# Patch and text embedding, state-space mixing, and expert-routed feed-forward layers

A Trainium2 kernel in raw Bass, and a series of changes to it. Each change is traced through the code, then its result is given.

The kernel first runs nine patch steps in which pixels are loaded, transposed into `XT`, multiplied on the tensor engine and stored as embedding rows in `h_rows`, while GPSIMD copies the text rows and zeroes the padding rows there. A software pipeline over 30 groups of three 128-row tiles then applies the state-space mixer and the router, with `zs`, `xs`, `Bs` and `Cs` cut over the `arena` columns that held `XT` and `patch_WT`, and `h_in` and the other `ar.take` buffers cut from the columns after them. A routing stage builds one-hot matrices in nine trips of ten tiles, and a last loop gathers rows per expert slot, applies that expert and scatters the result. Each engine runs its own instruction stream, and only counted semaphores such as `emb_v`, `txt_copied`, `hot_i` and `hot_k` order one engine or DMA against another.

## The inputs

The reference program's inputs, by name, type and shape:

~~~text
x: float32 [16, 3, 224, 224]
txt: float32 [16, 512, 192]
L0_tok_W: float32 [192, 768]
L0_tok_b: float32 [192]
L0_attn_W_in: float32 [192, 902]
L0_attn_conv_w: float32 [512, 4]
L0_attn_conv_b: float32 [512]
L0_attn_dt_bias: float32 [6]
L0_attn_A_log: float32 [6]
L0_attn_D: float32 [6]
L0_attn_norm_w: float32 [384]
L0_attn_W_out: float32 [384, 192]
L0_ffn_Ws: float32 [192, 9]
L0_ffn_bs: float32 [9]
L0_ffn_W1: float32 [9, 192, 768]
L0_ffn_b1: float32 [9, 768]
L0_ffn_W2: float32 [9, 768, 192]
L0_ffn_b2: float32 [9, 192]
~~~

## The kernel

This version passes the check below. Parts that the changes do not touch are left out, as marked.

~~~python
import numpy as np
from contextlib import ExitStack
import concourse.bass as bass
from concourse import mybir
TIMES = 16
N_PATCH = 196
N_TEXT = 512
POSITIONS = N_PATCH + N_TEXT
D = 192
DK0 = 128
DK1 = D - DK0
P = 128
POS_TILE = P // TIMES
GT = 3
GROUPS = -(-POSITIONS // (POS_TILE * GT))
TILES = GROUPS * GT
TOKENS = POSITIONS * TIMES
ROWS = TILES * P
D_INNER = 384
HEADS = 6
HEADDIM = 64
D_STATE = 64
PIX = 768
EXPERTS = 9
D_FF = 768
FCH = D_FF // P
SLOT_TILES = TOKENS // P + EXPERTS
ROW_W = 2 * D + 1
EPS = 1e-5
LOG1P_TERMS = 7
X_SCALE = 2.0 ** 10
PK = 2 * D
E_ROWS = DK1 + 2
class Group:
    def __init__(self, j, r, cycle=2):
        self.j, self.r, self.cycle = j, r, cycle
        self.par = r % 2
    @property
    def n(self):
        return self.j * self.cycle + self.r
    def shift(self, d):
        q = self.r + d
        return Group(self.j + q // self.cycle, q % self.cycle, self.cycle)
def at_least(eng, sem, value):
    if isinstance(value, int) and value <= 0:
        return
    eng.wait_ge(sem, value)
def settle(eng, always):
    eng.sem_inc(always, 1)
class Chain:
    def __init__(self, eng, sem, n, per):
        self.eng, self.sem, self.n, self.per, self.k = eng, sem, n, per, 0
    def step(self, ins):
        self.k += 1
        ins.then_inc(self.sem, 1)
    def sync(self):
        at_least(self.eng, self.sem, self.n * self.per + self.k)
    def link(self, ins):
        self.step(ins)
        self.sync()
    def done(self):
        assert self.k == self.per, (self.k, self.per)
def build_kernel(nc, x, txt, tok_W, tok_b, W_in, conv_w, conv_b, dt_bias, A_log, D_skip, norm_w, W_out,
                 Ws, bs, W1, b1, W2, b2, out):
    f32, bf16, f16, i32 = mybir.dt.float32, mybir.dt.bfloat16, mybir.dt.float16, mybir.dt.int32
    ALU, ACT, AX = mybir.AluOpType, mybir.ActivationFunctionType, mybir.AxisListType
    h_rows = nc.dram_tensor("h_rows", (ROWS, D), f32).ap()
    ffn_rows = nc.dram_tensor("ffn_rows", (ROWS, ROW_W), f32).ap()
    b1_rows = nc.dram_tensor("b1_rows", (2, EXPERTS * D_FF), f16).ap()
    b2_rows = nc.dram_tensor("b2_rows", (2, EXPERTS * D), f16).ap()
    ctx = ExitStack()
    with ctx:
        def sb(name, shape, dt=f32):
            return ctx.enter_context(nc.sbuf_tensor(name, shape, dt))
        def sem(name):
            return ctx.enter_context(nc.semaphore(name))
        def sems(name, n):
            return [sem(f"{name}{i}") for i in range(n)]
# ... lines 79 to 98 left out
        PROJ = 2 * D_INNER + HEADS
        IN_W = PROJ + 2 * D_STATE
# ... lines 101 to 119 left out
        HALF = 8 * 224
        RB = 2 * 3 * 14
        ET = N_PATCH // 2
# ... lines 123 to 135 left out
        STAGE = 2 * D_FF + FCH * D
        ARENA = STAGE + 21260
        arena = sb("arena", [P, ARENA])
        stage = arena[:, 0:STAGE]
        XTW = RB * 14
        XT = [[arena[:, STAGE + (2 * r + u) * XTW:STAGE + (2 * r + u + 1) * XTW] for u in range(2)] for r in range(2)]
        patch_WT = arena[:, STAGE + 4 * XTW:STAGE + 4 * XTW + 6 * D].rearrange("p (c i d) -> p c i d", c=3, i=2)
        class Area:
            def __init__(self, at=0):
                self.at = at
            def take(self, size, parts=P):
                a = arena[0:parts, self.at:self.at + size]
                self.at += size
                assert self.at <= ARENA, self.at
                return a
        ar = Area(STAGE)
        k3 = lambda ap, w: ap.rearrange("p (k w) -> p k w", w=w)
        zs = [k3(ar.take(GT * D_INNER), D_INNER) for _ in range(2)]
        xs = [k3(ar.take(GT * D_INNER), D_INNER) for _ in range(2)]
        Bs = [ar.take(GT * P, D_STATE) for _ in range(2)]
        Cs = [ar.take(GT * P, D_STATE) for _ in range(2)]
        h_in = [k3(ar.take(GT * D), D) for _ in range(2)]
        xn32 = k3(ar.take(GT * D), D)
        xn_h = k3(ar.take(GT * D).bitcast(f16), PK)
        xAC = ar.take(GT * P).bitcast(f16).rearrange("p (a k t) -> p a k t", a=2, k=GT)
        xDD = ar.take(GT * P // 2).bitcast(f16).rearrange("p (k t) -> p k t", k=GT)
        xE = ar.take(GT * P // 2).bitcast(f16).rearrange("p (k t) -> p k t", k=GT)
        rows_flat = [ar.take(GT * ROW_W) for _ in range(2)]
        rows = [k3(r, ROW_W) for r in rows_flat]
        rows_h = [k3(r.bitcast(f16), 2 * ROW_W) for r in rows_flat]
        n32 = k3(ar.take(GT * D), D)
        nAC = ar.take(GT * P).bitcast(f16).rearrange("p (a k t) -> p a k t", a=2, k=GT)
        nD = ar.take(GT * P // 2).bitcast(f16).rearrange("p (k t) -> p k t", k=GT)
        nE = ar.take(GT * P // 2).bitcast(f16).rearrange("p (k t) -> p k t", k=GT)
        decay_in = ar.take(GT * HEADS * TIMES)
        decay = ar.take(GT * HEADS * TIMES)
        G_m = k3(ar.take(GT * P), P)
        M_all = ar.take(GT * HEADS * P).rearrange("p (k h t) -> p k h t", k=GT, h=HEADS)
        xD = k3(ar.take(GT * D_INNER), D_INNER)
        y = k3(ar.take(GT * D_INNER), D_INNER)
        yT = k3(ar.take(GT * D_INNER), D_INNER)
        sq = ar.take(D_INNER)
        st1 = ar.take(GT * 6)
        mv1 = ar.take(GT * 2)
# ... lines 180 to 189 left out
        SH = GT * HEADS
# ... lines 191 to 198 left out
        HOT = 10
# ... lines 200 to 208 left out
        SL = SLOT_TILES
# ... lines 210 to 230 left out
        ps = ctx.enter_context(nc.psum_tensor("ps", [P, 8, 512], f32))
# ... lines 232 to 297 left out
        nlo_done = sem("nlo_done")
        t3_mm = sem("t3_mm")
        t3_ev = sem("t3_ev")
        lg_mm = sem("lg_mm")
        lg_read = sem("lg_read")
        sm_exp = sem("sm_exp")
        sm_c = sem("sm_c")
        row_done = sem("row_done")
        st_rows = sems("st_rows", 2)
        rt_g = sem("rt_g")
        rt_v = sem("rt_v")
        rt_a = sem("rt_a")
        hot_i, hot_q = sem("hot_i"), sem("hot_q")
        hot_k = sem("hot_k")
        hot_p = sem("hot_p")
        rt_count = sem("rt_count")
        rt_slots = sem("rt_slots")
        rt_done = sem("rt_done")
        f_ids = sem("f_ids")
        f_oids = sem("f_oids")
        f_rows = sems("f_rows", 4)
        f_out = sems("f_out", 4)
        fx_mm = sem("fx_mm")
        fx_ev = sem("fx_ev")
        hid_mm = sem("hid_mm")
        gelu_done = sems("gelu_done", 2)
# ... lines 324 to 329 left out
        def pair(q):
            return 2 + 2 * (q % 2)
# ... lines 332 to 334 left out
        N_SMALL_LOADS = 21
        PREP_V = 17
        MX_FIRST, MX_V = 8, 13
        SC_ROUTER, SC_ALL = 18, 29
        DT_LINKS = 9 + LOG1P_TERMS - 1
        RT_COUNT, RT_SLOT = 16, 35
        SM_LINKS = 8
        WP_BANKS = ((0, 5), (5, 5), (10, 4))
        T2_BANK = (2, 3, 4)
        Y_BANK = (7, 6, 7)
        O_BANK, O_COL = (1, 1, 0), (0, D, 0)
        def pix_move(group, u, q, w0, nw_):
            src = ps[:, 1 + 3 * u + q, 0:nw_ * RB].rearrange("p (w r) -> p w r", r=RB)
            dst = XT[group.par][u].rearrange("p (r w) -> p w r", w=14)[:, w0:w0 + nw_]
            return dst, src
        def valid(group, total=GROUPS):
            n = group.n
            return not isinstance(n, int) or 0 <= n < total
        LOOP0, LOOP1 = 6, 28
        SLOT_LOOP0, SLOT_LOOP1 = 4, 92
        def pipeline(eng, step, first=-1, loop0=LOOP0, loop1=LOOP1, last=GROUPS + 3, cycle=2):
            for n in range(first, loop0):
                step(Group(n // cycle, n % cycle, cycle))
            with eng.Fori(loop0 // cycle, loop1 // cycle) as j:
                for r in range(cycle):
                    step(Group(j, r, cycle))
            for n in range(loop1, last):
                step(Group(n // cycle, n % cycle, cycle))
        def patch_pipeline(eng, step, between=None, later_on=None):
            step(Group(0, 0))
            step(Group(0, 1))
            if between:
                between()
            with eng.Fori(1, 3) as j:
                step(Group(j, 0))
                step(Group(j, 1))
            step(Group(3, 0))
            if later_on:
                later_on()
            step(Group(3, 1))
            step(Group(4, 0))
        SPLIT_AT = [0, 1, 2, 3, 4, 5, LOOP1, LOOP1 + 1, LOOP1 + 2]
        def split_of(group):
            return SPLIT_AT.index(group.n) if isinstance(group.n, int) and group.n in SPLIT_AT else None
        def slot_pipeline(eng, step):
            pipeline(eng, step, -2, SLOT_LOOP0, SLOT_LOOP1, SLOT_TILES + 1, 4)
        def slot_valid(group):
            return valid(group, SLOT_TILES)
        def form_M(eng, k):
            g = G_m[:, k, :].rearrange("p (n j) -> p n j", j=TIMES).unsqueeze(1).to_broadcast([P, HEADS, POS_TILE, TIMES])
            d = decay.rearrange("p (k h j) -> p k h j", k=GT, h=HEADS)[:, k].unsqueeze(2).to_broadcast([P, HEADS, POS_TILE, TIMES])
            return eng.tensor_tensor(M_all[:, k].rearrange("p h (n j) -> p h n j", j=TIMES), g, d, ALU.mult)
        @block.sync
        def _(sp):
            sp.dma_start(patch_W, tok_W.rearrange("(a p) k -> p a k", a=2)).then_inc(ld_pw, 16)
            sp.dma_start(pix[0], x_blocks[0:RB, 0:HALF]).then_inc(ld_pix[0], 16)
            sp.dma_start(pix[1], x_blocks[0:RB, HALF:2 * HALF]).then_inc(ld_pix[1], 16)
            def load_pix(group):
                for u in range(2):
                    row0 = group.n * RB
                    if not isinstance(row0, int):
                        row0 = sp.snap(row0)
                    at_least(sp, pix_cut, group.n * 2 + u - 1)
                    sp.dma_start(pix[u], x_blocks[bass.ds(row0, RB), u * HALF:(u + 1) * HALF]).then_inc(ld_pix[u], 16)
            def load_stage(e):
                one = lambda ap: ap[bass.ds(e, 1)].rearrange("a p f -> p (a f)") if len(ap.shape) == 3 else ap[bass.ds(e, 1)]
                sp.dma_start(stage[:, 0:D_FF], one(W1[:, 0:DK0, :])).then_inc(ld_stage, 16)
                for i in range(2):
                    sp.dma_start(stage[i * DK1:(i + 1) * DK1, D_FF:2 * D_FF], one(W1[:, DK0:D, :])).then_inc(ld_stage, 16)
                sp.dma_start(stage[:, 2 * D_FF:STAGE].rearrange("p (a c d) -> p a c d", a=1, d=D),
                             W2.rearrange("e (c p) d -> p e c d", p=P)[:, bass.ds(e, 1)]).then_inc(ld_stage, 16)
            load_stage(0)
            load_pix(Group(0, 1))
            def patch_step(s):
                nxt, prv = s.shift(2), s.shift(-1)
                if valid(nxt, 8):
                    load_pix(nxt)
                if valid(prv, 8):
                    for b in range(2):
                        entry = prv.n * 2 + b
                        if not isinstance(entry, int):
                            entry = sp.snap(entry)
                        at_least(sp, emb_v, 2 * prv.n + b + 1)
                        sp.dma_start(emb_rows[:, bass.ds(entry, 1)], hp[b].unsqueeze(1)).then_inc(st_emb[b], 16)
                e = s.shift(1).n
                if not isinstance(e, int):
                    e = sp.snap(e)
                at_least(sp, mx_done, s.n + 1)
                load_stage(e if not isinstance(e, int) or e < EXPERTS else 0)
            def load_rows(dst, group, s):
                row0 = group.n * (GT * P)
                if not isinstance(row0, int):
                    row0 = sp.snap(row0)
                return dst, row0, s
            def load_h(group):
                dst, row0, s = load_rows(h_in[group.par], group, ld_h)
                at_least(sp, x32_done, group.n - 1)
                sp.dma_start(dst, h_rows[bass.ds(row0, GT * P), :].rearrange("(k p) d -> p k d", p=P)).then_inc(ld_h[group.par], 16)
            def load_res(group):
                dst, row0, s = load_rows(rows[group.par][:, :, D:2 * D], group, ld_res)
                at_least(sp, st_rows[group.par], 16 * group.j)
                sp.dma_start(dst, h_rows[bass.ds(row0, GT * P), :].rearrange("(k p) d -> p k d", p=P)).then_inc(ld_res[group.par], 16)
            def store_rows(group):
                row0 = group.n * (GT * P)
                if not isinstance(row0, int):
                    row0 = sp.snap(row0)
                at_least(sp, row_done, group.n + 1)
                sp.dma_start(ffn_rows[bass.ds(row0, GT * P), :].rearrange("(k p) d -> p k d", p=P), rows[group.par]).then_inc(st_rows[group.par], 16)
            def step(group):
                if valid(group.shift(2)):
# ... lines 445 to 451 left out
                    if e + 1 < EXPERTS:
                        sp.wait_ge(cv_hi, e + 1)
                        sp.wait_ge(cv_lo, e + 1)
                        load_stage(e + 1)
                if e == 1:
                    sp.wait_ge(bias_v, 4)
                    for r, (one, two) in enumerate(((b1_hi, b2_hi), (b1_lo, b2_lo))):
                        sp.dma_start(b1_rows[r].rearrange("(p c) -> p c", c=B1C), one[:, :]).then_inc(st_b, 16)
                        sp.dma_start(b2_rows[r].rearrange("(p c) -> p c", c=B2R), two[:, :]).then_inc(st_b, 16)
                    sp.wait_ge(st_b, 64)
                    sp.dma_start(W1E[DK1:E_ROWS, :, :].rearrange("a e f -> a (e f)"), b1_rows).then_inc(ld_experts, 16)
                    sp.dma_start(b2h[:, :, :].rearrange("a e f -> a (e f)"), b2_rows).then_inc(ld_experts, 16)
            def first_rows():
                sp.wait_ge(txt_copied, 16)
                load_h(Group(0, 0))
            patch_pipeline(sp, patch_step, None, first_rows)
            sp.wait_ge(pad_zeroed, 16)
            sp.wait_ge(st_emb[0], 16 * 8)
            sp.wait_ge(st_emb[1], 16 * 8)
            pipeline(sp, step)
            for r in range(4):
                sp.wait_ge(f_out[r], 16 * ((SLOT_TILES - r + 3) // 4))
        @block.gpsimd
        def _(pool):
            pool.memset(zeros, 0.0).then_inc(prep_g, 1)
            pool.memset(ident[:, :], 0.0).then_inc(prep_g, 1)
            pool.wait_ge(prep_g, 2)
            pool.affine_select(out=ident[:, :], in_=ident[:, :], compare_op=ALU.not_equal, fill=1.0, base=0,
                               pattern=[[-1, P]], channel_multiplier=1).then_inc(prep_g, 1)
            pool.memset(later[:, :], 1.0).then_inc(prep_g, 1)
            pool.memset(causal[:, :], 1.0).then_inc(prep_g, 1)
            pool.memset(minus_half[:, :], -0.5).then_inc(prep_g, 1)
            pool.wait_ge(prep_g, 6)
            pool.tensor_copy(ident_h[:, :], ident[:, :]).then_inc(prep_g, 1)
            pool.dma_start(h_rows[TOKENS:ROWS, :].rearrange("(p a) d -> p (a d)", p=96),
                           zeros[0:96, :]).then_inc(pad_zeroed, 16)
            blocks = [[-TIMES, POS_TILE], [0, TIMES]]
            up_blocks = [[TIMES, POS_TILE], [0, TIMES]]
            pool.affine_select(out=later[:, :], in_=later[:, :], compare_op=ALU.is_gt, fill=0.0, base=0,
                               pattern=[[-1, P]], channel_multiplier=1).then_inc(prep_g, 1)
            pool.affine_select(out=causal[:, :], in_=causal[:, :], compare_op=ALU.is_ge, fill=0.0, base=0,
                               pattern=[[1, P]], channel_multiplier=-1).then_inc(prep_g, 1)
            pool.wait_ge(prep_g, 9)
            pool.affine_select(out=later[:, :], in_=later[:, :], compare_op=ALU.is_ge, fill=0.0, base=TIMES - 1,
                               pattern=up_blocks, channel_multiplier=-1).then_inc(prep_g, 1)
            pool.affine_select(out=causal[:, :], in_=causal[:, :], compare_op=ALU.is_ge, fill=0.0, base=0,
                               pattern=blocks, channel_multiplier=1).then_inc(prep_g, 1)
            pool.iota(iota9p9[:, :], [[1, EXPERTS]], base=9, channel_multiplier=0,
                      allow_small_or_imprecise_dtypes=True).then_inc(prep_g, 1)
            pool.wait_ge(ld_pix[1], 16 * 4)
            pool.dma_start(h_rows[0:N_TEXT * TIMES, :].rearrange("(n b) d -> n b d", b=TIMES),
                           txt.rearrange("b n d -> n b d")).then_inc(txt_copied, 16)
            RMAX = bass.bass_isa.ReduceOp.max
            pool.wait_ge(mx_v, MX_FIRST)
            pool.partition_all_reduce(magnitude_all[:, 0:2], magnitude[:, 0:2], P, RMAX).then_inc(sc_g, 1)
            def power(src, dst, sem_, group, scale, ready, count, times=1.0):
                ch = Chain(pool, sem_, group.n, 2 if dst is rsy else 4)
                at_least(pool, ready, count)
                settle(pool, settled_g)
                neg, shift, mean = {id(rs1): (neg1, shift1, mv1), id(rs2): (neg2, shift2, mv2), id(rsy): (None, None, None)}[id(dst)]
                tmp = {id(rs1): var1, id(rs2): var2, id(rsy): ms}[id(dst)]
                ch.link(pool.tensor_scalar(tmp, src, scale / times ** 2, EPS / times ** 2, ALU.mult, ALU.add))
                ch.step(pool.tensor_tensor(dst, tmp, minus_half[:, 0:GT], ALU.pow))
                if neg is not None:
                    ch.sync()
                    settle(pool, settled_g)
                    ch.link(pool.tensor_scalar(neg, dst, -1.0, None, ALU.mult))
                    ch.step(pool.tensor_tensor(shift, neg, mean.rearrange("p (k s) -> p s k", s=2)[:, 0, :], ALU.mult))
                ch.done()
            def lo_parts(dst, src):
                pool.tensor_tensor(dst[:, :, D:D + DK1], src[:, :, DK0:D], dst[:, :, DK0:D], ALU.subtract)
                return pool.tensor_tensor(dst[:, :, D + DK1:PK], src[:, :, 0:DK0], dst[:, :, 0:DK0], ALU.subtract)
            def step(group):
# ... lines 525 to 548 left out
                if valid(group):
                    at_least(pool, silu_done, 4 * group.n + 3)
                    at_least(pool, y1_done, 3 * group.n)
                    for k in range(GT):
                        ins = pool.tensor_tensor(
                            xD[:, k, :].rearrange("p (h e) -> p h e", h=HEADS),
                            xs[group.par][:, k, :].rearrange("p (h e) -> p h e", h=HEADS),
                            D_bc[:, :].unsqueeze(2).to_broadcast([P, HEADS, HEADDIM]), ALU.mult)
                    ins.then_inc(xD_done, 1)
                if isinstance(group.n, int) and group.n == -1:
                    pool.wait_ge(mx_v, MX_V)
                    pool.partition_all_reduce(magnitude_all[:, 2:4], magnitude[:, 2:4], P, RMAX).then_inc(sc_g, 1)
            pipeline(pool, step)
            pool.wait_ge(st_rows[0], 16 * (GROUPS // 2))
            pool.wait_ge(st_rows[1], 16 * (GROUPS // 2))
            pool.iota(iota_q, [[1, P]], base=0, channel_multiplier=0, allow_small_or_imprecise_dtypes=True).then_inc(rt_g, 1)
            pool.iota(iota_i, [[1, SL]], base=0, channel_multiplier=0, allow_small_or_imprecise_dtypes=True).then_inc(rt_g, 1)
            pool.iota(iota_i16, [[1, SL]], base=0, channel_multiplier=0, allow_small_or_imprecise_dtypes=True).then_inc(rt_g, 1)
            pool.iota(row_p1, [[1, 1]], base=1, channel_multiplier=1, allow_small_or_imprecise_dtypes=True).then_inc(rt_g, 1)
            pool.memset(earlier_rows[:, :], 1.0).then_inc(rt_g, 1)
            pool.wait_ge(rt_g, 5)
            pool.affine_select(out=earlier_rows[:, :], in_=earlier_rows[:, :], compare_op=ALU.is_gt, fill=0.0, base=0,
                               pattern=[[1, P]], channel_multiplier=-1).then_inc(rt_g, 1)
            with pool.Fori(0, TILES // HOT) as j:
                k0 = pool.snap(j * HOT)
                ks = bass.ds(k0, HOT)
                pool.wait_ge(hot_i, j + 1)
                pool.tensor_tensor(at_i[:, ks, 0, :], at_i[:, ks, 1, :], iota_i16[:, ks].unsqueeze(2).to_broadcast([P, HOT, SL]), ALU.mult).then_inc(hot_k, 1)
            pool.wait_ge(rt_done, 1)
            def gather(t):
                at_least(pool, mix_done, t.n - 3)
                settle(pool, settled_g)
                pool.tensor_copy(ids_in[:, t.r:t.r + 1], row_ids[:, bass.ds(t.n, 1)]).then_inc(f_ids, 1)
                pool.wait_ge(f_ids, t.n + 1)
                settle(pool, settled_g)
                pool.indirect_dma_start(tok_row[t.r], None, ffn_rows,
                                        bass.IndirectOffsetOnAxis(ap=ids_in[:, t.r:t.r + 1], axis=0),
                                        bounds_check=ROWS - 1, oob_is_err=False).then_inc(f_rows[t.r], 16)
            def scatter(t):
                at_least(pool, f_out[t.r], 16 * t.j)
                settle(pool, settled_g)
                pool.tensor_copy(ids_out[:, t.r:t.r + 1], out_ids[:, bass.ds(t.n, 1)]).then_inc(f_oids, 1)
                pool.wait_ge(f_oids, t.n + 1)
                pool.wait_ge(mix_done, t.n + 1)
                settle(pool, settled_g)
                pool.indirect_dma_start(out_rows, bass.IndirectOffsetOnAxis(ap=ids_out[:, t.r:t.r + 1], axis=0),
                                        mixed[t.par], None,
                                        bounds_check=TOKENS - 1, oob_is_err=False).then_inc(f_out[t.r], 16)
            def slot_step(t):
                if slot_valid(t.shift(2)):
                    gather(t.shift(2))
                if slot_valid(t.shift(-1)):
                    scatter(t.shift(-1))
            slot_pipeline(pool, slot_step)
        @block.scalar
        def _(act):
            act.dma_start(tok_b_bc[:, :], tok_b.rearrange("(a d) -> a d", a=1).to_broadcast([P, D])).then_inc(ld_tb, 16)
            act.dma_start(conv_bc, conv_w.rearrange("(a c) k -> a (c k)", a=1).to_broadcast([P, 2048])).then_inc(ld_w, 16)
            for dst, rows_ in ((Wa, W_in[0:DK0, :]), (Wb[0:DK1], W_in[DK0:D, :]), (Wb[DK1:P], W_in[DK0:D, :])):
                act.dma_start(dst[:, 0:768], rows_[:, 0:768]).then_inc(ld_w, 16)
# ... lines 609 to 613 left out
            act.dma_start(in_bias[:, 768:PROJ], dt_bias.rearrange("(a c) -> a c", a=1)).then_inc(ld_w, 16)
            act.dma_start(small_in[:, 0:6], A_log.rearrange("(a c) -> a c", a=1).to_broadcast([P, 6])).then_inc(ld_w, 16)
            act.dma_start(D_bc[:, :], D_skip.rearrange("(a c) -> a c", a=1).to_broadcast([P, 6])).then_inc(ld_w, 16)
            act.dma_start(Wo[:, :, :], W_out.rearrange("(c p) d -> p c d", p=P)).then_inc(ld_w, 16)
            act.dma_start(ws_in[:, 0:EXPERTS], Ws[0:DK0, :]).then_inc(ld_w, 16)
# ... lines 619 to 624 left out
            def between():
                act.wait_ge(ld_w, 16 * N_SMALL_LOADS)
                act.activation(neg_A[:, :], small_in[:, 0:6], ACT.Exp).then_inc(prep_a, 1)
            def later_on():
                act.wait_ge(bias_v, 2)
                for r in range(2):
                    act.dma_start(WiE[DK1 + r:DK1 + r + 1, :], in_bias_h[:, r, :]).then_inc(ld_w, 16)
                    act.dma_start(WsE[DK1 + r:DK1 + r + 1, :], bs_h[:, r * EXPERTS:(r + 1) * EXPERTS]).then_inc(ld_w, 16)
            def patch_step(s):
                if valid(s, 8):
                    for u in range(2):
                        act.wait_ge(pix_T, s.n * 2 + u + 1)
                        at_least(act, emb_mm, 2 * (s.n - 1))
                        for q in (0, 1):
                            last = act.activation(*pix_move(s, u, q, *WP_BANKS[q]), ACT.Copy)
                        last.then_inc(pix_ev_a, 1)
            patch_pipeline(act, patch_step, between, later_on)
            def step(group):
                nxt, prv, pp, p3 = group.shift(1), group.shift(-1), group.shift(-2), group.shift(-3)
                par = group.par
                def tanh(q):
# ... lines 646 to 653 left out
                    if q < 3:
                        act.activation(zs[par][:, q, :], ps[:, b, 0:384], ACT.Tanh, scale=inv_in[:, 0:1])
                        act.activation(xs[par][:, q, :], ps[:, b + 1, 0:384], ACT.Tanh, scale=inv_in[:, 0:1]).then_inc(th_done, 1)
                    else:
                        act.activation(Bs[par], ps[0:D_STATE, b, 0:384], ACT.Tanh, scale=inv_in[0:D_STATE, 0:1])
                        act.activation(Cs[par], ps[0:D_STATE, b + 1, 0:384], ACT.Tanh, scale=inv_in[0:D_STATE, 0:1]).then_inc(th_done, 1)
                def square(k):
                    if not valid(prv):
                        return
                    at_least(act, y2_done, 3 * prv.n + k + 1)
                    if k == 0:
                        at_least(act, rsy_c, 2 * prv.n)
                    at_least(act, sq_done, 3 * prv.n + k)
                    act.activation(sq, y[:, k, :], ACT.Square, accum_out=ssq[:, k:k + 1]).then_inc(sq_done, 1)
                def move_y(k):
                    if not valid(prv):
                        return
                    if k == 0:
                        at_least(act, o_mm, 3 * prv.n)
                    at_least(act, t2_mm, 3 * prv.n + k + 1)
                    act.activation(yT[:, k, :], ps[:, T2_BANK[k], 0:384], ACT.Copy).then_inc(t2_ev, 1)
                def move_split(AC, DD, E, sem_):
                    act.activation(AC, ps[:, 0, 0:384].bitcast(f16).rearrange("p (a k t) -> p a k t", a=2, k=GT), ACT.Copy).then_inc(sem_, 1)
                    src = ps[:, 1, 0:192].bitcast(f16).rearrange("p (k t) -> p k t", k=GT)
                    act.activation(DD, src, ACT.Copy).then_inc(sem_, 1)
                    act.activation(E[0:DK1], src[0:DK1], ACT.Copy).then_inc(sem_, 1)
# ... lines 680 to 684 left out
                if valid(prv):
                    at_least(act, L_mm, prv.n + 1)
                    at_least(act, M_v, prv.n)
                    at_least(act, M_g, 2 * prv.n)
                    act.activation(decay, ps[:, 6, 0:GT * HEADS * TIMES], ACT.Exp).then_inc(E_done, 1)
                tanh(1)
                square(0)
# ... lines 692 to 734 left out
            with act.Fori(0, TILES // HOT) as j:
                k0 = act.snap(j * HOT)
                ks = bass.ds(k0, HOT)
                act.wait_ge(hot_k, j + 1)
                act.activation(at_i[:, ks, 1, :], at_i[:, ks, 1, :], ACT.Identity, scale=row_p1).then_inc(hot_p, 1)
            act.wait_ge(rt_slots, 1)
            act.activation(sums, ps[:, 0, 0:2 * SL], ACT.Copy).then_inc(rt_a, 1)
            def slot_step(t):
                if slot_valid(t):
                    at_least(act, hid_mm, t.n + 1)
                    for i, bank in enumerate((3, 1)):
                        at_least(act, lo_done[i], t.n)
                        act.activation(g32[i].rearrange("p (b f) -> p b f", b=2), ps[:, bank:bank + 2, 0:384], ACT.Gelu, scale=inv_h[:, 0:1]).then_inc(gelu_done[i], 1)
                        at_least(act, gelu_done[i], t.n + 1)
                        at_least(act, two_mm, t.n - 1)
                        act.activation(g_hi[i][t.par], g32[i], ACT.Identity, scale=g_scale[:, 0:1]).then_inc(hi_done[i], 1)
            slot_pipeline(act, slot_step)
        @block.vector
        def _(dve):
            def cut(group):
                for u in range(2):
                    at_least(dve, ld_pix[u], 16 * (group.n + 1))
                    at_least(dve, pix_T, 2 * group.n + u - 1)
                    dve.tensor_copy(pix_by_patch[u].rearrange("p (w i j) -> p w i j", i=8, j=16),
                                    pix[u].rearrange("p (i w j) -> p w i j", i=8, j=16)).then_inc(pix_cut, 1)
                    if not isinstance(group.n, int) or group.n > 0:
                        move_pixels(group.shift(-1), u)
            def move_pixels(group, u):
                at_least(dve, pix_T, group.n * 2 + u + 1)
                at_least(dve, emb_mm, 2 * (group.n - 1))
                dve.tensor_copy(*pix_move(group, u, 2, *WP_BANKS[2])).then_inc(pix_ev_v, 1)
# ... lines 766 to 771 left out
            def set_scales(cols, links):
                c = Chain(dve, sc_v, 0, 0)
                c.k = links
                c.link(dve.tensor_scalar(magnitude_all[:, cols], magnitude_all[:, cols], 2.0 ** -20, 2.0 ** 60, ALU.max, ALU.min))
                c.link(dve.tensor_scalar(bits[:, cols].bitcast(i32), magnitude_all[:, cols].bitcast(i32), 0x7f800000, None, ALU.bitwise_and))
                c.step(dve.tensor_scalar(scale[:, cols].bitcast(i32), bits[:, cols].bitcast(i32), -1.0, float(268 << 23), ALU.mult, ALU.add))
                c.link(dve.tensor_scalar(inverse[:, cols], bits[:, cols], 2.0 ** -14, None, ALU.mult))
                return c
# ... lines 780 to 798 left out
                def largest(dst, src):
                    return dve.tensor_reduce(dst, src, AX.X, ALU.max, apply_absolute_value=True)
# ... lines 801 to 811 left out
            def split_small():
                dve.wait_ge(sc_g, 1)
                sc = set_scales(slice(0, 2), 0)
                s0, s1 = scale[:, 0:1], scale[:, 1:2]
# ... lines 816 to 828 left out
                assert sc.k == SC_ROUTER, sc.k
            def patch_step(s):
                nxt, prv = s.shift(1), s.shift(-1)
                if valid(nxt, 8):
# ... lines 833 to 836 left out
                if valid(prv, 8):
                    if not valid(prv.shift(-1)):
                        dve.wait_ge(ld_tb, 16)
                    for b in range(2):
                        at_least(dve, emb_mm, 2 * prv.n + b + 1)
                        at_least(dve, st_emb[b], 16 * prv.n)
                        dve.tensor_tensor(hp[b], ps[0:ET, 7 * b, 0:2 * D].rearrange("p (f d) -> p f d", f=2),
                                          tok_b_bc[0:ET, :].unsqueeze(1).to_broadcast([ET, 2, D]), ALU.add).then_inc(emb_v, 1)
                at_least(dve, ld_stage, 64 * (s.n + 1))
                dve.tensor_reduce(sizes[:, bass.ds(s.n, 1)], stage[:, 0:2 * D_FF], AX.X, ALU.max, apply_absolute_value=True)
                dve.tensor_reduce(sizes2[:, bass.ds(s.n, 1)], stage[:, 2 * D_FF:STAGE], AX.X, ALU.max, apply_absolute_value=True).then_inc(mx_done, 1)
            patch_pipeline(dve, patch_step, between, split_small)
            dve.memset(xE[DK1:E_ROWS], X_SCALE)
            dve.memset(nE[DK1:E_ROWS], X_SCALE).then_inc(prep_v, 1)
            def expert_scales():
# ... lines 852 to 861 left out
                assert mx.k == MX_V, mx.k
                dve.wait_ge(sc_g, 2)
                sc = set_scales(slice(2, 4), SC_ROUTER)
                sc.step(dve.tensor_scalar(inv_h[:, :], inverse[:, 2:3], 1.0 / X_SCALE, None, ALU.mult))
# ... lines 866 to 875 left out
            def step(group):
# ... lines 877 to 881 left out
                def silu(q):
# ... lines 883 to 886 left out
                    if q < 3:
# ... lines 888 to 891 left out
                        dve.scalar_tensor_tensor(zs[par][:, q, :], zs[par][:, q, :], 1.0, ps[:, b, 0:384], ALU.add, ALU.mult)
                        dve.scalar_tensor_tensor(xs[par][:, q, :], xs[par][:, q, :], 1.0, ps[:, b + 1, 0:384], ALU.add, ALU.mult).then_inc(silu_done, 1)
                    else:
                        dve.scalar_tensor_tensor(Bs[par], Bs[par], 1.0, ps[0:D_STATE, b, 0:384], ALU.add, ALU.mult)
                        dve.scalar_tensor_tensor(Cs[par], Cs[par], 1.0, ps[0:D_STATE, b + 1, 0:384], ALU.add, ALU.mult).then_inc(silu_done, 1)
                def y_tile(k):
                    if not valid(prv):
                        return
                    at_least(dve, y_mm, 3 * prv.n + k + 1)
                    if k == 0:
                        at_least(dve, xD_done, prv.n + 1)
                        at_least(dve, t2_mm, 3 * prv.n)
                        at_least(dve, sq_done, 3 * prv.n)
                    dve.tensor_tensor(y[:, k, :], ps[:, Y_BANK[k], 0:384], xD[:, k, :], ALU.add).then_inc(y1_done, 1)
                    at_least(dve, y1_done, 3 * prv.n + k + 1)
                    dve.scalar_tensor_tensor(y[:, k, :], y[:, k, :], inv_in2[:, 0:1], zs[prv.par][:, k, :], ALU.mult, ALU.mult).then_inc(y2_done, 1)
                def statistics(ch, st, mv, src):
                    for k in range(GT):
                        ch.step(dve.bn_stats(st[:, 6 * k:6 * k + 6], src[:, k]))
                    ch.sync()
                    settle(dve, settled_v)
                    for k in range(GT):
                        ch.step(dve.bn_aggr(mv[:, 2 * k:2 * k + 2], st[:, 6 * k:6 * k + 6]))
                    ch.done()
                silu(0)
                silu(1)
                if valid(prv):
                    at_least(dve, E_done, prv.n + 1)
                    dve.tensor_tensor(decay.rearrange("p (s j) -> p s j", j=TIMES), decay.rearrange("p (s j) -> p s j", j=TIMES),
                                      dts.unsqueeze(2).to_broadcast([P, SH, TIMES]), ALU.mult).then_inc(dec_done, 1)
                    at_least(dve, dec_done, prv.n + 1)
                    at_least(dve, Gm_done, prv.n + 1)
# ... lines 924 to 1010 left out
                if dt_on:
# ... lines 1012 to 1022 left out
                    dve.tensor_tensor(decay_in.rearrange("p (s j) -> p s j", j=TIMES),
                                      a_.unsqueeze(2).to_broadcast([P, SH, TIMES]),
                                      causal16[:, :].unsqueeze(1).to_broadcast([P, SH, TIMES]), ALU.mult).then_inc(dec_in_done, 1)
                if valid(group):
                    at_least(dve, G_mm, group.n + 1)
                    at_least(dve, M_v, group.n)
                    at_least(dve, M_g, 2 * group.n)
                    dve.tensor_tensor(G_m, ps[:, 7, 0:384].rearrange("p (k t) -> p k t", k=GT),
                                      causal_s[:, :].unsqueeze(1).to_broadcast([P, GT, P]), ALU.mult).then_inc(Gm_done, 1)
                if isinstance(group.n, int) and group.n == -1:
                    expert_scales()
# ... lines 1034 to 1077 left out
            rc.link(dve.tensor_scalar(ints[2], ints[0], 7, None, ALU.logical_shift_right))
            rc.step(dve.tensor_copy(slot_q, ints[1]))
            rc.link(dve.tensor_copy(slot_i, ints[2]))
            assert rc.k == RT_SLOT, rc.k
            dve.wait_ge(rt_g, 6)
            with dve.Fori(0, TILES // HOT) as j:
                k0 = dve.snap(j * HOT)
                ks = bass.ds(k0, HOT)
                dve.tensor_tensor(at_i[:, ks, 1, :], iota_i16.unsqueeze(1).to_broadcast([P, HOT, SL]),
                                  slot_i[:, ks].unsqueeze(2).to_broadcast([P, HOT, SL]), ALU.is_equal).then_inc(hot_i, 1)
                dve.tensor_tensor(at_q[:, ks, :], iota_q.unsqueeze(1).to_broadcast([P, HOT, P]),
                                  slot_q[:, ks].unsqueeze(2).to_broadcast([P, HOT, P]), ALU.is_equal).then_inc(hot_q, 1)
            rc.link(dve.tensor_tensor(past, iota_i.unsqueeze(2).to_broadcast([P, SL, EXPERTS]),
                                      tile_end.unsqueeze(1).to_broadcast([P, SL, EXPERTS]), ALU.is_ge))
            rc.link(dve.tensor_reduce(expert_f, past, AX.X, ALU.add))
            rc.link(dve.tensor_scalar(expert_f, expert_f, float(EXPERTS - 1), None, ALU.min))
            rc.link(dve.tensor_copy(expert_ids, expert_f))
            dve.wait_ge(rt_a, 1)
            rc.link(dve.tensor_scalar(empty, sums[:, SL:2 * SL], 0.5, float(ROWS), ALU.is_lt, ALU.mult))
            rc.link(dve.scalar_tensor_tensor(row_f, sums[:, 0:SL], float(P), sums[:, SL:2 * SL], ALU.mult, ALU.add))
            rc.link(dve.scalar_tensor_tensor(row_f, row_f, -1.0, empty, ALU.add, ALU.add))
            rc.link(dve.tensor_copy(row_ids, row_f))
            rc.link(dve.tensor_scalar(row_tmp, row_ids, TIMES - 1, None, ALU.bitwise_and))
            rc.link(dve.tensor_copy(time_f, row_tmp))
            rc.link(dve.tensor_scalar(row_tmp, row_ids, 4, None, ALU.logical_shift_right))
            rc.link(dve.tensor_copy(row_f, row_tmp))
            rc.step(dve.tensor_scalar(empty, row_f, N_TEXT - 0.5, -float(POSITIONS), ALU.is_gt, ALU.mult))
            rc.link(dve.tensor_scalar(sums[:, 0:SL], row_f, POSITIONS - 0.5, float(POSITIONS), ALU.is_gt, ALU.mult))
            rc.link(dve.scalar_tensor_tensor(empty, empty, float(N_PATCH), sums[:, 0:SL], ALU.add, ALU.add))
            rc.link(dve.tensor_tensor(row_f, row_f, empty, ALU.add))
# ... lines 1108 to 1142 left out
        def _(pe):
# ... lines 1144 to 1150 left out
            last.then_inc(prep_pe, 1)
            def patch_step(s):
                prv = s.shift(-1)
                if valid(s, 8):
# ... lines 1155 to 1180 left out
            def step(group):
                nxt, prv, pp, p3 = group.shift(1), group.shift(-1), group.shift(-2), group.shift(-3)
                par = group.par
                def split_T(src, sem_):
                    AC, DD = ps[:, 0, :].bitcast(f16), ps[:, 1, :].bitcast(f16)
                    for k in range(GT):
                        nc.tensor.transpose(AC[:, k * P:(k + 1) * P], src[:, k, 0:DK0], ident_h[:, :])
                        nc.tensor.transpose(AC[:, (GT + k) * P:(GT + k + 1) * P], src[:, k, D + DK1:PK], ident_h[:, :])
                        last = nc.tensor.transpose(DD[:, k * P:(k + 1) * P], src[:, k, DK0:D + DK1], ident_h[:, :])
                    last.then_inc(sem_, 1)
# ... lines 1191 to 1227 left out
                if valid(prv):
                    at_least(pe, dec_in_done, prv.n + 1)
                    if valid(pp):
                        at_least(pe, y1_done, 3 * pp.n + 2)
                    nc.tensor.matmul(ps[:, 6, 0:GT * HEADS * TIMES], later[:, :], decay_in, start=True, stop=True).then_inc(L_mm, 1)
                proj(group, 1)
                if valid(pp) or valid(p3):
# ... lines 1235 to 1297 left out
            def add_tiles(j, first=False, last=False):
                pe.wait_ge(hot_q, j + 1)
                pe.wait_ge(hot_k, j + 1)
                pe.wait_ge(hot_p, j + 1)
                for i in range(HOT):
                    k = j * HOT + i
                    ins = nc.tensor.matmul(ps[:, 0, 0:2 * SL], at_q[:, bass.ds(k, 1), :], at_i[:, bass.ds(k, 1), :, :],
                                           start=first and i == 0, stop=last and i == HOT - 1)
                return ins
            add_tiles(0, first=True)
            with pe.Fori(1, TILES // HOT - 1) as j:
                add_tiles(j)
            add_tiles(TILES // HOT - 1, last=True).then_inc(rt_slots, 1)
            pe.wait_ge(ld_experts, 16 * 2)
            pe.wait_ge(cv_hi, EXPERTS)
            pe.wait_ge(cv_lo, EXPERTS)
            pe.wait_ge(rt_done, 2)
            def load_expert(t):
                return pe.value_load(expert_ids[0:1, bass.ds(t.n, 1)], min_val=0, max_val=EXPERTS - 1)
            def slot_step(t):
                nxt, prv = t.shift(1), t.shift(-1)
                if slot_valid(t):
                    e = load_expert(t)
                    at_least(pe, fx_ev, t.n + 1)
                    T = fT[t.par]
# ... lines 1323 to 1356 left out
_INS = ['x', 'txt', 'L0_tok_W', 'L0_tok_b', 'L0_attn_W_in', 'L0_attn_conv_w', 'L0_attn_conv_b', 'L0_attn_dt_bias',
        'L0_attn_A_log', 'L0_attn_D', 'L0_attn_norm_w', 'L0_attn_W_out', 'L0_ffn_Ws', 'L0_ffn_bs', 'L0_ffn_W1',
        'L0_ffn_b1', 'L0_ffn_W2', 'L0_ffn_b2']
_OUTS = [((TIMES, POSITIONS, D), 'float32')]
def kernel(**inputs):
# ... lines 1362 to 1367 left out
    for name in _INS:
        a = _np.ascontiguousarray(inputs[name])
        arrays[f"in_{name}_dram"] = a
        args.append(nc.dram_tensor(f"in_{name}_dram", a.shape, _mybir.dt.from_np(a.dtype), kind="ExternalInput").ap())
    for i, (shape, dtype) in enumerate(_OUTS):
        dt = _mybir.dt.from_np(_np.dtype(dtype))
        args.append(nc.dram_tensor(f"out_{i}_dram", shape, dt, kind="ExternalOutput").ap())
# ... lines 1375 to 1378 left out
~~~

## The check

Each version is built for the chip and then run in the instruction-level simulator with its race detector on. The run must end, and the outputs must be finite and agree with the reference within bounds. A version can fail by a data race (a PSUM bank conflict among them), a semaphore race, a deadlock, NaN or inf, wrong values, a read of memory that it has not written, or a refusal by the build. The simulator fills memory that was never written with NaN and refuses most reads of bytes that still belong to an earlier tile.

## Change 1, to the kernel above

~~~diff
--- before.py
+++ after.py
@@ -27,7 +27,7 @@
 SLOT_TILES = TOKENS // P + EXPERTS
 ROW_W = 2 * D + 1
 EPS = 1e-5
-LOG1P_TERMS = 7
+LOG1P_TERMS = 8
 X_SCALE = 2.0 ** 10
 PK = 2 * D
 E_ROWS = DK1 + 2
@@ -150,16 +150,16 @@
                 return a
         ar = Area(STAGE)
         k3 = lambda ap, w: ap.rearrange("p (k w) -> p k w", w=w)
-        zs = [k3(ar.take(GT * D_INNER), D_INNER) for _ in range(2)]
-        xs = [k3(ar.take(GT * D_INNER), D_INNER) for _ in range(2)]
-        Bs = [ar.take(GT * P, D_STATE) for _ in range(2)]
-        Cs = [ar.take(GT * P, D_STATE) for _ in range(2)]
         h_in = [k3(ar.take(GT * D), D) for _ in range(2)]
         xn32 = k3(ar.take(GT * D), D)
         xn_h = k3(ar.take(GT * D).bitcast(f16), PK)
         xAC = ar.take(GT * P).bitcast(f16).rearrange("p (a k t) -> p a k t", a=2, k=GT)
         xDD = ar.take(GT * P // 2).bitcast(f16).rearrange("p (k t) -> p k t", k=GT)
         xE = ar.take(GT * P // 2).bitcast(f16).rearrange("p (k t) -> p k t", k=GT)
+        zs = [k3(ar.take(GT * D_INNER), D_INNER) for _ in range(2)]
+        xs = [k3(ar.take(GT * D_INNER), D_INNER) for _ in range(2)]
+        Bs = [ar.take(GT * P, D_STATE) for _ in range(2)]
+        Cs = [ar.take(GT * P, D_STATE) for _ in range(2)]
         rows_flat = [ar.take(GT * ROW_W) for _ in range(2)]
         rows = [k3(r, ROW_W) for r in rows_flat]
         rows_h = [k3(r.bitcast(f16), 2 * ROW_W) for r in rows_flat]
@@ -307,8 +307,7 @@
         rt_g = sem("rt_g")
         rt_v = sem("rt_v")
         rt_a = sem("rt_a")
-        hot_i, hot_q = sem("hot_i"), sem("hot_q")
-        hot_k = sem("hot_k")
+        hot_i, hot_q, hot_k = sem("hot_i"), sem("hot_q"), sem("hot_k")
         hot_p = sem("hot_p")
         rt_count = sem("rt_count")
         rt_slots = sem("rt_slots")
@@ -498,7 +497,7 @@
                                pattern=blocks, channel_multiplier=1).then_inc(prep_g, 1)
             pool.iota(iota9p9[:, :], [[1, EXPERTS]], base=9, channel_multiplier=0,
                       allow_small_or_imprecise_dtypes=True).then_inc(prep_g, 1)
-            pool.wait_ge(ld_pix[1], 16 * 4)
+            pool.wait_ge(ld_pix[1], 16 * 3)
             pool.dma_start(h_rows[0:N_TEXT * TIMES, :].rearrange("(n b) d -> n b d", b=TIMES),
                            txt.rearrange("b n d -> n b d")).then_inc(txt_copied, 16)
             RMAX = bass.bass_isa.ReduceOp.max
@@ -569,11 +568,6 @@
             pool.wait_ge(rt_g, 5)
             pool.affine_select(out=earlier_rows[:, :], in_=earlier_rows[:, :], compare_op=ALU.is_gt, fill=0.0, base=0,
                                pattern=[[1, P]], channel_multiplier=-1).then_inc(rt_g, 1)
-            with pool.Fori(0, TILES // HOT) as j:
-                k0 = pool.snap(j * HOT)
-                ks = bass.ds(k0, HOT)
-                pool.wait_ge(hot_i, j + 1)
-                pool.tensor_tensor(at_i[:, ks, 0, :], at_i[:, ks, 1, :], iota_i16[:, ks].unsqueeze(2).to_broadcast([P, HOT, SL]), ALU.mult).then_inc(hot_k, 1)
             pool.wait_ge(rt_done, 1)
             def gather(t):
                 at_least(pool, mix_done, t.n - 3)
@@ -1087,6 +1081,8 @@
                                   slot_i[:, ks].unsqueeze(2).to_broadcast([P, HOT, SL]), ALU.is_equal).then_inc(hot_i, 1)
                 dve.tensor_tensor(at_q[:, ks, :], iota_q.unsqueeze(1).to_broadcast([P, HOT, P]),
                                   slot_q[:, ks].unsqueeze(2).to_broadcast([P, HOT, P]), ALU.is_equal).then_inc(hot_q, 1)
+                dve.wait_ge(hot_i, j + 1)
+                dve.tensor_tensor(at_i[:, ks, 0, :], at_i[:, ks, 1, :], iota_i16[:, ks].unsqueeze(2).to_broadcast([P, HOT, SL]), ALU.mult).then_inc(hot_k, 1)
             rc.link(dve.tensor_tensor(past, iota_i.unsqueeze(2).to_broadcast([P, SL, EXPERTS]),
                                       tile_end.unsqueeze(1).to_broadcast([P, SL, EXPERTS]), ALU.is_ge))
             rc.link(dve.tensor_reduce(expert_f, past, AX.X, ALU.add))
~~~

The change puts `h_in` and the `xn`/`x` split buffers ahead of `zs`, `xs`, `Bs` and `Cs` in `arena`, adds a log term, lowers a `ld_pix[1]` wait and moves the `hot_k` product to the vector engine. Two things are to be checked: whether the `hot_k` product runs between the `hot_i` comparison and the `hot_p` scaling, and whether `first_rows` loads `h_in[0]` over no `XT` bytes still in use.

The vector loop raises `hot_i` on the comparison that fills `at_i[:, ks, 1, :]`, waits for it with `dve.wait_ge(hot_i, j + 1)`, and raises `hot_k` on the product. The scaling begins after `act.wait_ge(hot_k, j + 1)`, and `dve.wait_ge(rt_g, 6)` covers `iota_i16`. Over nine trips the product stands between the two.

Counted from `STAGE`, `XT` fills columns 0 to 4703 in four buffers of 1176, and `h_in[0]` now takes columns 0 to 575, inside `XT[0][0]`. `first_rows` runs after patch step 6. That step waited for `emb_v` at 2 * 5 + 2 = 12, whose additions had waited for `emb_mm` at 12: the matmuls of groups 0 to 5.

Group 6 has `par` 0, so its matmuls read `XT[0][0]`. The sync engine first learns of their end through `emb_v` in step 7. In `load_h`, `at_least(sp, x32_done, group.n - 1)` receives -1 and returns, and `txt_copied` counts only the text copy. The load therefore overwrites pixels that the tensor engine may still be reading, a data race on `arena`.

Verdict: it fails with a data race.

Result: the version failed with a data race.

~~~text
RaceCondition: Single-core race (core 0)
WRITE(arena) without proper synchronization with prior op READ(arena) which is PE instruction #381, but this WRITE is only synchronized with PE instructions through #352. The current op is SDMA packets on HWDGE queue of SP (qSPDynamicHW) engines 0,1,2,3,4,5,6,7,8,9,10,11,12,13,14,15 (#61 on engine 0).
Prior Instruction I-4996 :  PE Matmult wait:S[emb_v]>=11 out=[dt.float32@ps_set:[[4096, 98], [1, 192]]] in=[dt.float32@arena_set+7392:[[23948, 128], [1, 192]], dt.float32@arena_set+2688:[[23948, 128], [1, 98]]] start_tensor_calc=True stop_tensor_calc=False tile_size=(128, 128) tile_position=(0, 0) 
[cut]
~~~

## Change 2, to the kernel above

~~~diff
--- before.py
+++ after.py
@@ -421,6 +421,11 @@
                     e = sp.snap(e)
                 at_least(sp, mx_done, s.n + 1)
                 load_stage(e if not isinstance(e, int) or e < EXPERTS else 0)
+            patch_pipeline(sp, patch_step)
+            sp.wait_ge(pad_zeroed, 16)
+            sp.wait_ge(st_emb[0], 16 * 8)
+            sp.wait_ge(st_emb[1], 16 * 8)
+            sp.wait_ge(txt_copied, 16)
             def load_rows(dst, group, s):
                 row0 = group.n * (GT * P)
                 if not isinstance(row0, int):
@@ -461,13 +466,7 @@
                     sp.wait_ge(st_b, 64)
                     sp.dma_start(W1E[DK1:E_ROWS, :, :].rearrange("a e f -> a (e f)"), b1_rows).then_inc(ld_experts, 16)
                     sp.dma_start(b2h[:, :, :].rearrange("a e f -> a (e f)"), b2_rows).then_inc(ld_experts, 16)
-            def first_rows():
-                sp.wait_ge(txt_copied, 16)
-                load_h(Group(0, 0))
-            patch_pipeline(sp, patch_step, None, first_rows)
-            sp.wait_ge(pad_zeroed, 16)
-            sp.wait_ge(st_emb[0], 16 * 8)
-            sp.wait_ge(st_emb[1], 16 * 8)
+            load_h(Group(0, 0))
             pipeline(sp, step)
             for r in range(4):
                 sp.wait_ge(f_out[r], 16 * ((SLOT_TILES - r + 3) // 4))
~~~

The change runs the sync engine's whole `patch_pipeline` and its waits, with `txt_copied` now last, before `load_h(Group(0, 0))`, which `first_rows` formerly issued inside that pipeline. Two things are to be checked: whether no engine needs `ld_h` for group 0 to finish work that the remaining patch steps wait on, and whether every `h_rows` row that `load_h` reads is still written before the load is issued.

The sync engine's `patch_step` waits on `pix_cut`, `emb_v` and `mx_done`. The vector lines that raise them stand behind `ld_pix`, `pix_T`, `emb_mm`, `st_emb` and `ld_stage`: pixels, patch matmuls, embedding stores and staged weights. Before steps 7 and 8 the vector engine also waits for `sc_g` at 1 in `split_small`, which GPSIMD raises ahead of its `pipeline`, having issued the text copy without waiting for its end. `h_in` feeds the group pipeline, which starts after the patch steps. The text copy waits for `ld_pix[1]` at 64, and the fourth such load is issued in patch step 1 (groups 0 and 1 up front, 2 in step 0, 3 in step 1). The new wait on `txt_copied` thus follows everything that it depends on, and no circle forms.

`load_h(Group(0, 0))` reads GT * P = 384 rows, 0 to 383. The text copy writes rows 0 to 8191, and `sp.wait_ge(txt_copied, 16)` stands before the load. Patch steps 1 to 8 issue eight stores per `st_emb` semaphore, so 16 * 8 is reached, and `pad_zeroed` covers rows 11328 to 11519. One load of group 0 still precedes `pipeline(sp, step)`, so `ld_h` keeps its count. Every row is written before it is read.

Verdict: it passes the check.

Result: the version passed the check.

## Change 3, to the kernel above

~~~diff
--- before.py
+++ after.py
@@ -27,7 +27,7 @@
 SLOT_TILES = TOKENS // P + EXPERTS
 ROW_W = 2 * D + 1
 EPS = 1e-5
-LOG1P_TERMS = 7
+LOG1P_TERMS = 8
 X_SCALE = 2.0 ** 10
 PK = 2 * D
 E_ROWS = DK1 + 2
@@ -152,14 +152,14 @@
         k3 = lambda ap, w: ap.rearrange("p (k w) -> p k w", w=w)
         zs = [k3(ar.take(GT * D_INNER), D_INNER) for _ in range(2)]
         xs = [k3(ar.take(GT * D_INNER), D_INNER) for _ in range(2)]
-        Bs = [ar.take(GT * P, D_STATE) for _ in range(2)]
-        Cs = [ar.take(GT * P, D_STATE) for _ in range(2)]
         h_in = [k3(ar.take(GT * D), D) for _ in range(2)]
         xn32 = k3(ar.take(GT * D), D)
         xn_h = k3(ar.take(GT * D).bitcast(f16), PK)
         xAC = ar.take(GT * P).bitcast(f16).rearrange("p (a k t) -> p a k t", a=2, k=GT)
         xDD = ar.take(GT * P // 2).bitcast(f16).rearrange("p (k t) -> p k t", k=GT)
         xE = ar.take(GT * P // 2).bitcast(f16).rearrange("p (k t) -> p k t", k=GT)
+        Bs = [ar.take(GT * P, D_STATE) for _ in range(2)]
+        Cs = [ar.take(GT * P, D_STATE) for _ in range(2)]
         rows_flat = [ar.take(GT * ROW_W) for _ in range(2)]
         rows = [k3(r, ROW_W) for r in rows_flat]
         rows_h = [k3(r.bitcast(f16), 2 * ROW_W) for r in rows_flat]
@@ -307,8 +307,7 @@
         rt_g = sem("rt_g")
         rt_v = sem("rt_v")
         rt_a = sem("rt_a")
-        hot_i, hot_q = sem("hot_i"), sem("hot_q")
-        hot_k = sem("hot_k")
+        hot_i, hot_q, hot_k = sem("hot_i"), sem("hot_q"), sem("hot_k")
         hot_p = sem("hot_p")
         rt_count = sem("rt_count")
         rt_slots = sem("rt_slots")
@@ -498,7 +497,7 @@
                                pattern=blocks, channel_multiplier=1).then_inc(prep_g, 1)
             pool.iota(iota9p9[:, :], [[1, EXPERTS]], base=9, channel_multiplier=0,
                       allow_small_or_imprecise_dtypes=True).then_inc(prep_g, 1)
-            pool.wait_ge(ld_pix[1], 16 * 4)
+            pool.wait_ge(ld_pix[1], 16 * 3)
             pool.dma_start(h_rows[0:N_TEXT * TIMES, :].rearrange("(n b) d -> n b d", b=TIMES),
                            txt.rearrange("b n d -> n b d")).then_inc(txt_copied, 16)
             RMAX = bass.bass_isa.ReduceOp.max
@@ -569,11 +568,6 @@
             pool.wait_ge(rt_g, 5)
             pool.affine_select(out=earlier_rows[:, :], in_=earlier_rows[:, :], compare_op=ALU.is_gt, fill=0.0, base=0,
                                pattern=[[1, P]], channel_multiplier=-1).then_inc(rt_g, 1)
-            with pool.Fori(0, TILES // HOT) as j:
-                k0 = pool.snap(j * HOT)
-                ks = bass.ds(k0, HOT)
-                pool.wait_ge(hot_i, j + 1)
-                pool.tensor_tensor(at_i[:, ks, 0, :], at_i[:, ks, 1, :], iota_i16[:, ks].unsqueeze(2).to_broadcast([P, HOT, SL]), ALU.mult).then_inc(hot_k, 1)
             pool.wait_ge(rt_done, 1)
             def gather(t):
                 at_least(pool, mix_done, t.n - 3)
@@ -1087,6 +1081,8 @@
                                   slot_i[:, ks].unsqueeze(2).to_broadcast([P, HOT, SL]), ALU.is_equal).then_inc(hot_i, 1)
                 dve.tensor_tensor(at_q[:, ks, :], iota_q.unsqueeze(1).to_broadcast([P, HOT, P]),
                                   slot_q[:, ks].unsqueeze(2).to_broadcast([P, HOT, P]), ALU.is_equal).then_inc(hot_q, 1)
+                dve.wait_ge(hot_i, j + 1)
+                dve.tensor_tensor(at_i[:, ks, 0, :], at_i[:, ks, 1, :], iota_i16[:, ks].unsqueeze(2).to_broadcast([P, HOT, SL]), ALU.mult).then_inc(hot_k, 1)
             rc.link(dve.tensor_tensor(past, iota_i.unsqueeze(2).to_broadcast([P, SL, EXPERTS]),
                                       tile_end.unsqueeze(1).to_broadcast([P, SL, EXPERTS]), ALU.is_ge))
             rc.link(dve.tensor_reduce(expert_f, past, AX.X, ALU.add))
~~~

The change places `Bs` and `Cs` after `xE` in `arena`, so `h_in` follows `xs`, adds a log term, lowers a `ld_pix[1]` wait and moves the `hot_k` product to the vector engine. Two things are to be checked: whether `h_in[0]` shares no bytes with `XT` or `patch_WT` while patch steps still use them, and whether the `hot_k` product is complete before the `hot_p` scaling overwrites its input.

Counted from `STAGE`, `XT[1][1]` ends at column 4703 and `patch_WT` holds 4704 to 5855. With `zs` and `xs` taking 2304 columns each, `h_in[0]` now takes 4608 to 5183: 96 columns of `XT[1][1]` and the first 480 of `patch_WT`.

`first_rows` issues the load after patch step 6 and before steps 7 and 8. In step 6 the sync engine waited for `emb_v` at 12, which the vector engine raised behind `emb_mm` at 12. That covers the patch matmuls of groups 0 to 5. Groups 6 and 7 still multiply by `patch_WT`, and their ends reach the sync engine through `emb_v` only in steps 7 and 8. The guard in `load_h` gets -1 and returns, and `txt_copied` says nothing of the tensor engine. The load can replace weights while group 6's matmuls read them.

The `hot_k` product follows `dve.wait_ge(hot_i, j + 1)`, and the scaling waits `act.wait_ge(hot_k, j + 1)`, so that place holds. The unordered write to `arena` is a data race.

Verdict: it fails with a data race.

Result: the version failed with a data race.

~~~text
RaceCondition: Single-core race (core 0)
WRITE(arena) without proper synchronization with prior op READ(arena) which is PE instruction #399, but this WRITE is only synchronized with PE instructions through #352. The current op is SDMA packets on HWDGE queue of SP (qSPDynamicHW) engines 0,1,2,3,4,5,6,7,8,9,10,11,12,13,14,15 (#61 on engine 0).
Prior Instruction I-5015 :  PE Matmult out=[dt.float32@ps_set+3776:[[4096, 98], [1, 192]]] in=[dt.float32@arena_set+7392:[[23948, 128], [1, 192]], dt.float32@arena_set+3374:[[23948, 128], [1, 98]]] start_tensor_calc=True stop_tensor_calc=False tile_size=(128, 128) tile_position=(0, 0) 
[cut]
~~~

## Change 4, on top of change 2

~~~diff
--- before.py
+++ after.py
@@ -27,7 +27,7 @@
 SLOT_TILES = TOKENS // P + EXPERTS
 ROW_W = 2 * D + 1
 EPS = 1e-5
-LOG1P_TERMS = 7
+LOG1P_TERMS = 8
 X_SCALE = 2.0 ** 10
 PK = 2 * D
 E_ROWS = DK1 + 2
@@ -307,8 +307,7 @@
         rt_g = sem("rt_g")
         rt_v = sem("rt_v")
         rt_a = sem("rt_a")
-        hot_i, hot_q = sem("hot_i"), sem("hot_q")
-        hot_k = sem("hot_k")
+        hot_i, hot_q, hot_k = sem("hot_i"), sem("hot_q"), sem("hot_k")
         hot_p = sem("hot_p")
         rt_count = sem("rt_count")
         rt_slots = sem("rt_slots")
@@ -497,7 +496,7 @@
                                pattern=blocks, channel_multiplier=1).then_inc(prep_g, 1)
             pool.iota(iota9p9[:, :], [[1, EXPERTS]], base=9, channel_multiplier=0,
                       allow_small_or_imprecise_dtypes=True).then_inc(prep_g, 1)
-            pool.wait_ge(ld_pix[1], 16 * 4)
+            pool.wait_ge(ld_pix[1], 16 * 3)
             pool.dma_start(h_rows[0:N_TEXT * TIMES, :].rearrange("(n b) d -> n b d", b=TIMES),
                            txt.rearrange("b n d -> n b d")).then_inc(txt_copied, 16)
             RMAX = bass.bass_isa.ReduceOp.max
@@ -568,11 +567,6 @@
             pool.wait_ge(rt_g, 5)
             pool.affine_select(out=earlier_rows[:, :], in_=earlier_rows[:, :], compare_op=ALU.is_gt, fill=0.0, base=0,
                                pattern=[[1, P]], channel_multiplier=-1).then_inc(rt_g, 1)
-            with pool.Fori(0, TILES // HOT) as j:
-                k0 = pool.snap(j * HOT)
-                ks = bass.ds(k0, HOT)
-                pool.wait_ge(hot_i, j + 1)
-                pool.tensor_tensor(at_i[:, ks, 0, :], at_i[:, ks, 1, :], iota_i16[:, ks].unsqueeze(2).to_broadcast([P, HOT, SL]), ALU.mult).then_inc(hot_k, 1)
             pool.wait_ge(rt_done, 1)
             def gather(t):
                 at_least(pool, mix_done, t.n - 3)
@@ -1086,6 +1080,8 @@
                                   slot_i[:, ks].unsqueeze(2).to_broadcast([P, HOT, SL]), ALU.is_equal).then_inc(hot_i, 1)
                 dve.tensor_tensor(at_q[:, ks, :], iota_q.unsqueeze(1).to_broadcast([P, HOT, P]),
                                   slot_q[:, ks].unsqueeze(2).to_broadcast([P, HOT, P]), ALU.is_equal).then_inc(hot_q, 1)
+                dve.wait_ge(hot_i, j + 1)
+                dve.tensor_tensor(at_i[:, ks, 0, :], at_i[:, ks, 1, :], iota_i16[:, ks].unsqueeze(2).to_broadcast([P, HOT, SL]), ALU.mult).then_inc(hot_k, 1)
             rc.link(dve.tensor_tensor(past, iota_i.unsqueeze(2).to_broadcast([P, SL, EXPERTS]),
                                       tile_end.unsqueeze(1).to_broadcast([P, SL, EXPERTS]), ALU.is_ge))
             rc.link(dve.tensor_reduce(expert_f, past, AX.X, ALU.add))
~~~

The change raises `LOG1P_TERMS` to 8, starts the text copy after three `ld_pix[1]` loads instead of four, and moves the `hot_k` product from GPSIMD into the vector engine's loop. Two things are to be checked: whether the product reads finished `at_i` and `iota_i16` values before the `hot_p` scaling rewrites `at_i`, and whether the chain counted by `DT_LINKS` has as many links as the new term count gives.

GPSIMD raises `rt_g` six times, the third on `iota_i16`, and `dve.wait_ge(rt_g, 6)` stands before the loop. In each of the nine trips the comparison into `at_i[:, ks, 1, :]` raises `hot_i`, and `dve.wait_ge(hot_i, j + 1)` holds the product until it is complete. That wait matters within one engine too: the Trainium skill's page "VectorE: DVE Perf Modes" says the drain does not make a same-engine read after a write safe, and that a semaphore does. The product raises `hot_k`, for which both the scaling and `add_tiles` wait at j + 1. So the inputs are finished, and they are rewritten only after the product is done.

`DT_LINKS = 9 + LOG1P_TERMS - 1` is a formula, so the eighth term lifts it from 15 to 16, one link for one term of a series whose lines are not printed, and group bases `self.n * self.per` in `Chain.sync` move with it.

The text copy now starts at `ld_pix[1]` 48. Its source is the input `txt`, its target rows 0 to 8191 lie apart from the patch and padding rows, and `txt_copied` is still waited on before `load_h`.

Verdict: it passes the check.

Result: the version passed the check.

## Change 5, on top of change 4

~~~diff
--- before.py
+++ after.py
@@ -420,11 +420,6 @@
                     e = sp.snap(e)
                 at_least(sp, mx_done, s.n + 1)
                 load_stage(e if not isinstance(e, int) or e < EXPERTS else 0)
-            patch_pipeline(sp, patch_step)
-            sp.wait_ge(pad_zeroed, 16)
-            sp.wait_ge(st_emb[0], 16 * 8)
-            sp.wait_ge(st_emb[1], 16 * 8)
-            sp.wait_ge(txt_copied, 16)
             def load_rows(dst, group, s):
                 row0 = group.n * (GT * P)
                 if not isinstance(row0, int):
@@ -465,7 +460,13 @@
                     sp.wait_ge(st_b, 64)
                     sp.dma_start(W1E[DK1:E_ROWS, :, :].rearrange("a e f -> a (e f)"), b1_rows).then_inc(ld_experts, 16)
                     sp.dma_start(b2h[:, :, :].rearrange("a e f -> a (e f)"), b2_rows).then_inc(ld_experts, 16)
-            load_h(Group(0, 0))
+            def first_rows():
+                sp.wait_ge(txt_copied, 16)
+                load_h(Group(0, 0))
+            patch_pipeline(sp, patch_step, None, first_rows)
+            sp.wait_ge(pad_zeroed, 16)
+            sp.wait_ge(st_emb[0], 16 * 8)
+            sp.wait_ge(st_emb[1], 16 * 8)
             pipeline(sp, step)
             for r in range(4):
                 sp.wait_ge(f_out[r], 16 * ((SLOT_TILES - r + 3) // 4))
~~~

The change moves the sync engine's `patch_pipeline` back below `step` and issues `load_h(Group(0, 0))` from `first_rows`, after a `txt_copied` wait and before the last two patch steps. Two things are to be checked: whether the rows that this load reads are all written once `txt_copied` reaches 16, and whether `h_in[0]` lies clear of the `XT` and `patch_WT` bytes that the remaining patch steps use.

`load_h(Group(0, 0))` reads 384 rows, 0 to 383, and the text copy writes rows 0 to 8191. `first_rows` runs `sp.wait_ge(txt_copied, 16)` first; the Trainium skill's page "DMA: Bandwidth & Descriptors" states that the full 16 means all data has landed. The copy itself waits for `ld_pix[1]` at 48, and the third such load is issued in patch step 0, six steps earlier in the same stream, so the wait is satisfied. Patch and padding rows are read only by later loads inside `pipeline(sp, step)`, which stands after the `pad_zeroed` and both `st_emb` waits.

Counted from `STAGE`, `XT` holds columns 0 to 4703 and `patch_WT` 4704 to 5855. In this layout `zs` and `xs` take 2304 columns each and `Bs` and `Cs` 768 each, so `h_in[0]` holds 6144 to 6719, 288 columns past the end of `patch_WT`. `stage` lies below column 0. Patch steps 7 and 8 reload `stage` and their groups' pixels pass through `XT`, so the early load writes bytes that neither step uses.

Verdict: it passes the check.

Result: the version passed the check.
